# A change to a kernel

A Trainium2 kernel in Tile for eight cores. Each change is traced through the code before it is run; then its result is given, and at the end why.

## The inputs

From the reference program:

~~~python
kernel_name = 'mk_metaformer_d1_conv_nhwc512_r4_25d84a'
~~~

The reference program's inputs, by name, type and shape, before any split over the cores:

~~~text
x: bfloat16 [16, 16, 48, 128]
L0_conv_Wq: bfloat16 [128, 128]
L0_conv_Wk: bfloat16 [128, 128]
L0_conv_Wv: bfloat16 [128, 128]
L0_conv_Wo: bfloat16 [128, 128]
L0_conv_rel_pos_bias: bfloat16 [95, 8]
L0_conv_particle_rel_pos_bias: bfloat16 [31, 8]
L0_ffn_Wg: bfloat16 [128, 8]
L0_ffn_W1: bfloat16 [8, 128, 512]
L0_ffn_b1: bfloat16 [8, 512]
L0_ffn_W2: bfloat16 [8, 512, 128]
L0_ffn_b2: bfloat16 [8, 128]
~~~

## The kernel

This version passes the check below.

~~~python
import math
import concourse.bass as bass
import concourse.tile as tile
from concourse import mybir
from concourse.masks import make_identity
BF = mybir.dt.bfloat16
F32 = mybir.dt.float32
ALU = mybir.AluOpType
ACTF = mybir.ActivationFunctionType
NB = 2
T, N, C = 48, 16, 128
L = T * N
TL, TG = 6, 8
NI = 12
MASK = -1.0e30
def input_shard_spec():
    return {"x": (("core_a", "core_b", "hbm"), None, None, None)}
def kernel(tc: tile.TileContext, ins: dict, outs: list) -> None:
    nc = tc.nc
    x, out = ins["x"], outs[0]
    Wq, Wk, Wv, Wo = (ins["L0_conv_" + n] for n in ("Wq", "Wk", "Wv", "Wo"))
    rel, prel = ins["L0_conv_rel_pos_bias"], ins["L0_conv_particle_rel_pos_bias"]
    Wg, W1, b1, W2, b2 = (ins["L0_ffn_" + n] for n in ("Wg", "W1", "b1", "W2", "b2"))
    from contextlib import ExitStack
    with ExitStack() as ctx:
        const = ctx.enter_context(tc.sbuf_pool(name="const", bufs=1))
        work = ctx.enter_context(tc.sbuf_pool(name="work", bufs=2))
        ppool = ctx.enter_context(tc.sbuf_pool(name="ppool", bufs=6))
        hpool = ctx.enter_context(tc.sbuf_pool(name="hpool", bufs=1))
        spool = ctx.enter_context(tc.sbuf_pool(name="spool", bufs=1))
        ps_m = ctx.enter_context(tc.psum_pool(name="ps_m", bufs=1))
        ps_six = ctx.enter_context(tc.psum_pool(name="ps_six", bufs=1))
        def six_at(off):
            def view(shape, dtype=F32, name="six"):
                return ps_six.tile(shape, dtype, name=name, offset=4 * off)[:]
            return view
        m_count = [0]
        m_tags = [["m0", "m1"]]
        def m_tile(shape, dtype, name):
            m_count[0] += 1
            return ps_m.tile(shape, dtype, name=name, tag=m_tags[0][m_count[0] % len(m_tags[0])])
        halves = [True]
        def mm(out, lhsT, rhs, start=True, stop=True):
            for c0 in ((0, 64) if halves[0] else (0,)):
                c = slice(c0, c0 + 64) if halves[0] else slice(0, 128)
                nc.tensor.matmul(out[c], lhsT=lhsT[:, c], rhs=rhs, start=start, stop=stop, skip_group_check=True)
        def tp(out, in_, ident=None):
            ident = identity if ident is None else ident
            for c0 in ((0, 64) if halves[0] else (0,)):
                c = slice(c0, c0 + 64) if halves[0] else slice(0, 128)
                nc.tensor.transpose(out[c], in_[:, c], ident[:])
        ET = mybir.EngineType
        ctx.enter_context(tc.manual_schedule(engines={ET.PE, ET.Activation, ET.DVE, ET.Pool}))
        X = const.tile([128, NB, L], BF, name="X")
        def load_x(eng, b, c0=0, c1=TL * C):
            eng.dma_start(out=X[:, b, c0:c1], in_=x[b].rearrange("n (tg tl) c -> (n tg) (tl c)", tl=TL)[:, c0:c1])
        wq = const.tile([128, 128], BF, name="wq")
        wk = const.tile([128, 128], BF, name="wk")
        wv = const.tile([128, 128], BF, name="wv")
        Tt = const.tile([128, T, 8], BF, name="Tt")
        Pt = const.tile([128, N, 8], BF, name="Pt")
        ra, pa = rel[:, :], prel[:, :]
        def load_tables(eng, h0):
            eng.dma_start(out=Tt[h0 + 16:h0 + 64].rearrange("p t h -> p (t h)"),
                          in_=bass.AP(ra.tensor, ra.offset, [[8, 48], [1, 384]]))
            eng.dma_start(out=Pt[h0:h0 + 16].rearrange("p t h -> p (t h)"),
                          in_=bass.AP(pa.tensor, pa.offset, [[8, 16], [1, 128]]))
        load_x(nc.sync, 0, 0, 384)
        load_x(nc.sync, 0, 384, 768)
        eps1 = const.tile([128, 1], F32, name="eps1")
        Et = const.tile([128, T], BF, name="Et")
        En = const.tile([128, N], BF, name="En")
        maskc = const.tile([128, 4], F32, name="maskc")
        nc.vector.memset(eps1[:], 1e-6)
        for t_ in (Et, En, maskc):
            nc.vector.memset(t_[:], 1.0)
        warm = const.tile([128, 512], BF, name="warm")
        nc.vector.memset(warm[:], 0.0)
        nc.vector.memset(Tt[:], 0.0)
        nc.vector.memset(Pt[:], 0.0)
        load_tables(nc.sync, 64)
        nc.sync.dma_start(out=wk[:], in_=Wk[:, :])
        nc.sync.dma_start(out=wq[:], in_=Wq[:, :])
        nc.sync.dma_start(out=wv[:], in_=Wv[:, :])
        load_tables(nc.sync, 0)
        load_x(nc.sync, 1)
        woa = const.tile([128, 2, 128], BF, name="woa")
        wg = const.tile([128, 8], BF, name="wg")
        b2r = const.tile([128, 128], BF, name="b2r")
        w1 = const.tile([128, 8, 512], BF, name="w1")
        w1raw = const.tile([128, 8, 512], BF, name="w1raw")
        w1last = const.tile([128, 8, 512], BF, name="w1last")
        w2 = const.tile([128, 32, 128], BF, name="w2")
        w1f = w1[:].rearrange("p e f -> p (e f)")
        def late_loads():
            for a in range(4):
                nc.sync.dma_start(out=woa[32 * a:32 * a + 16, :, :],
                                  in_=Wo[:, :].rearrange("(g a e) c -> a e g c", g=2, a=4)[a])
            nc.sync.dma_start(out=wg[:], in_=Wg[:, :])
            nc.sync.dma_start(out=b2r[0:8], in_=b2[:, :])
            wl = W1[:, 127, :]
            nc.sync.dma_start(out=w1last[:], in_=bass.AP(wl.tensor, wl.offset, [[0, 128], [128 * 512, 8], [1, 512]]))
            for e in range(0, 8, 4):
                nc.sync.dma_start(out=w1raw[:, e:e + 4, :], in_=W1[e:e + 4].rearrange("e d f -> d e f"))
            for e in range(0, 8, 4):
                nc.sync.dma_start(out=w2[:, 4 * e:4 * e + 16, :],
                                  in_=W2[e:e + 4].rearrange("e (i p) d -> p (e i) d", p=128))
        mhalf = const.tile([128, 6], F32, name="mhalf")
        ebase = const.tile([128, 6], F32, name="ebase")
        sel4 = const.tile([128, 4], BF, name="sel4")
        onec = const.tile([128, 1], BF, name="onec")
        for t_ in (sel4, onec):
            nc.vector.memset(t_[:], 1.0)
        nc.vector.memset(b2r[:], 0.0)
        nc.vector.memset(mhalf[:], -0.5)
        nc.vector.memset(ebase[:], math.e)
        ident = identity = const.tile([128, 128], BF, name="ident")
        perm = const.tile([128, 128], BF, name="perm")
        def half_consts(h0):
            hs = slice(h0, h0 + 64)
            nc.gpsimd.affine_select(out=Et[hs], in_=Et[hs], pattern=[[1, T]],
                                    compare_op=ALU.is_equal, fill=0.0, base=-63, channel_multiplier=1)
            nc.gpsimd.affine_select(out=En[hs], in_=En[hs], pattern=[[1, N]],
                                    compare_op=ALU.is_equal, fill=0.0, base=-15, channel_multiplier=1)
        def head_mask(h0):
            m = maskc[h0:h0 + 64]
            nc.gpsimd.affine_select(out=m, in_=m, pattern=[[-16, 4]],
                                    compare_op=ALU.is_ge, fill=0.0, base=0, channel_multiplier=1)
            nc.gpsimd.affine_select(out=m, in_=m, pattern=[[16, 4]],
                                    compare_op=ALU.is_ge, fill=0.0, base=15, channel_multiplier=-1)
        def causal(h0):
            hs = slice(h0, h0 + 64)
            nc.gpsimd.affine_select(out=Tt[hs], in_=Tt[hs], pattern=[[-1, T], [0, 8]],
                                    compare_op=ALU.is_ge, fill=MASK, base=63, channel_multiplier=-1)
        QAt = [const.tile([128, 2, L], BF, name=f"qa{b}") for b in range(NB)]
        QA = [[QAt[b][:, g] for g in range(2)] for b in range(NB)]
        KBt = [const.tile([128, 2, 4, NI, 64], BF, name=f"kb{b}") for b in range(NB)]
        KB = [[KBt[b][:, g] for g in range(2)] for b in range(NB)]
        VB = [const.tile([128, NI, 4, 64], BF, name=f"vb{b}") for b in range(NB)]
        qrows = [slice(0, 64), slice(64, 128)]
        brows = [slice(64, 128), slice(0, 64)]
        def onehot_rows(copy, g, parts=(0, 1)):
            r = brows[g]
            o = QA[0][g][r].rearrange("p (t n) -> p t n", n=N)
            if 0 in parts:
                copy(out=o, in_=Et[r].unsqueeze(2).broadcast_to([64, T, N]))
            if 1 in parts:
                copy(out=o[0:16], in_=En[r][0:16].unsqueeze(1).broadcast_to([16, T, N]))
        def bias_rows(eng, g, i0, ni):
            r = brows[g]
            eng.tensor_tensor(
                out=KB[0][g][r, :, i0:i0 + ni, :].rearrange("p a i (tl n) -> p a (i tl) n", n=N),
                in0=Tt[r, 4 * i0:4 * (i0 + ni), 4 * g:4 * g + 4].rearrange("p t a -> p a t").unsqueeze(3).broadcast_to([64, 4, 4 * ni, N]),
                in1=Pt[r, :, 4 * g:4 * g + 4].rearrange("p n a -> p a n").unsqueeze(2).broadcast_to([64, 4, 4 * ni, N]),
                op=ALU.add)
        def vb_static(b, eng):
            for e_, i0 in zip(eng, (0, 6)):
                e_.memset(VB[b][:, i0:i0 + 6], 0.0)
        def vb_ones(b, eng):
            for a2 in range(2):
                eng.memset(VB[b][64 * a2:64 * a2 + 64, :, :, 32 * a2 + 16:32 * a2 + 17], 1.0)
        def ln_stats(src, tg, nt=TL):
            st = work.tile([128, nt, 6], F32, name="st", tag="st" + tg)
            mv = work.tile([128, nt, 2], F32, name="mv", tag="mv" + tg)
            for tl in range(nt):
                nc.vector.bn_stats(out=st[:, tl, :], in_=src[:, tl, :])
            for tl in range(nt):
                nc.vector.bn_aggr(out=mv[:, tl, :], in_=st[:, tl, :])
            return mv
        def ln_rstd(mv, eps, tg, nt=TL):
            rs = work.tile([128, nt], F32, name="rs", tag="rs" + tg)
            ve = work.tile([128, nt], F32, name="ve", tag="ve" + tg)
            nc.vector.tensor_scalar(out=ve[:], in0=mv[:, :, 1], scalar1=eps, scalar2=None, op0=ALU.add)
            nc.gpsimd.tensor_tensor(out=rs[:], in0=ve[:], in1=mhalf[:, 0:nt], op=ALU.pow)
            return rs
        def ln_apply(src, dst, mv, rs, tls=range(TL)):
            for tl in tls:
                nc.vector.tensor_scalar(out=dst[:, tl, :], in0=src[:, tl, :], scalar1=mv[:, tl, 0:1],
                                        scalar2=rs[:, tl:tl + 1], op0=ALU.subtract, op1=ALU.mult)
        def x_tok(b):
            return X[:, b, :].rearrange("p (tl c) -> p tl c", c=C)
        XT = [const.tile([128, L], BF, name=f"XT{b}") for b in range(NB)]
        kT = [const.tile([128, L], BF, name=f"kT{b}") for b in range(NB)]
        def make_xt(b, xn, after=None):
            pt = m_tile([128, TL, 128], BF, "pt")
            for tl in range(TL):
                tp(pt[:, tl, :], xn[:, tl, :], perm)
            if after is not None:
                after()
            xt_out(b, pt)
        def xt_out(b, pt):
            for h in range(2):
                nc.vector.tensor_copy(
                    XT[b][:].rearrange("c (tg tl n) -> c tl tg n", tl=TL, n=N)[:, :, 4 * h:4 * h + 4],
                    pt[:].rearrange("c tl (tg n) -> c tl tg n", n=N)[:, :, 4 * h:4 * h + 4])
        def proj(b, w, h, out=None):
            p = m_tile([128, 384], F32, "pj") if out is None else out
            mm(p, w, XT[b][:, 384 * h:384 * h + 384])
            return p
        def k_out(b, p, h, c0=0, c1=384):
            nc.vector.tensor_copy(kT[b][:, 384 * h + c0:384 * h + c1], p[:, c0:c1])
        def q_out(b, p, c0, n, g, eng):
            r = qrows[g]
            o, i = QA[b][g][r, c0:c0 + n], p[r, 0:n]
            if eng is nc.scalar:
                nc.scalar.mul(out=o, in_=i, mul=0.25)
            else:
                nc.vector.tensor_scalar(out=o, in0=i, scalar1=0.25, scalar2=None, op0=ALU.mult)
        def k_blocks(b, g, i0, ni, src=None, eng=nc.vector):
            r = qrows[g]
            for ua in range(4):
                src = kT[b] if src is None else src
                eng.tensor_scalar(out=KB[b][g][r, ua, i0:i0 + ni, :],
                                  in0=src[r, 64 * i0:64 * (i0 + ni)].rearrange("p (i k) -> p i k", k=64),
                                  scalar1=maskc[r, ua:ua + 1], scalar2=None, op0=ALU.mult)
        def v_proj(b, i0):
            pv = m_tile([128, 6, 4, 16], F32, "pv")
            for i in range(6):
                for a2 in range(2):
                    nc.tensor.matmul(pv[64 * a2:64 * a2 + 64, i], lhsT=XT[b][:, 64 * (i0 + i):64 * (i0 + i) + 64],
                                     rhs=wv[:].rearrange("c (p a e) -> c a p e", a=2, e=16)[:, a2],
                                     start=(i == 0), stop=(i == 5), skip_group_check=True)
            for a2 in range(2):
                r = slice(64 * a2, 64 * a2 + 64)
                nc.vector.tensor_copy(VB[b][r, i0:i0 + 6, :, 32 * a2:32 * a2 + 16], pv[r])
        last_exp = [None]
        NOSYNC = mybir.DependencyInfo(mybir.DependencyClass.NoSync, mybir.DependencyReason.DATA)
        pieces = []
        pos = 0
        for i in range(NI):
            for u in range(2):
                q = 64 * i
                while q < L:
                    n = min(512 - pos % 512, (512 if q < 512 else L) - q)
                    pieces.append((pos, n, i, u, q))
                    pos += n
                    q += n
        total = pos
        first_k, last_k = {}, {}
        ptiles = []
        for t0 in range(0, total, 1024):
            mine = [pc for pc in pieces if t0 <= pc[0] < t0 + 1024]
            lists = [[pc for pc in mine if pc[3] == u] for u in range(2)]
            av = []
            while any(lists):
                av += [l.pop(0) for l in lists if l]
            ptiles.append((t0, min(1024, total - t0), mine, av))
        for tile_ in ptiles:
            for pc in tile_[3]:
                key = (pc[3], pc[4] >= 512)
                first_k.setdefault(key, pc)
                last_k[key] = pc
        lo_end = max(j for j, t_ in enumerate(ptiles) for pc in t_[3] if pc[4] < 512)
        s_count = [0]
        def s_step(b, g, tile_):
            t0, w, mine, _ = tile_
            S = six_at(1024 * (s_count[0] % 2))([128, 1024])
            s_count[0] += 1
            P = ppool.tile([128, 1024], BF, name="P")
            for (p, n, i, u, q) in mine:
                for a2 in range(2):
                    rows = slice(64 * a2, 64 * a2 + 64)
                    nc.tensor.matmul(S[rows, p - t0:p - t0 + n], lhsT=KB[b][g][:, 2 * u + a2, i, :],
                                     rhs=QA[b][g][:, q:q + n], start=True, stop=True)
            last_exp[0] = nc.scalar.activation(out=P[:, :w], in_=S[:, :w], func=ACTF.Exp)
            return P
        def av_step(b, g, tile_, P, accs):
            t0, w, _, av = tile_
            for pc in av:
                p, n, i, u, q = pc
                hi = q >= 512
                q0 = q - 512 * hi
                nc.tensor.matmul(accs[hi][64 * u:64 * u + 64, q0:q0 + n], lhsT=VB[b][:, i, 2 * g + u, :],
                                     rhs=P[:, p - t0:p - t0 + n], start=first_k[(u, hi)] is pc,
                                     stop=last_k[(u, hi)] is pc, skip_group_check=True)
        YSt = [const.tile([128, 2, L], BF, name=f"ys{b}") for b in range(NB)]
        YS = [[YSt[b][:, g] for g in range(2)] for b in range(NB)]
        def attention_stream(order, stages):
            slots = [(b, g, j) for (b, g) in order for j in range(len(ptiles))]
            accs = {}
            pend = []
            def flush():
                b, g, j, P = pend.pop(0)
                if j == 0:
                    accs[(b, g)] = [six_at(2048)([128, 512]), six_at(2560)([128, 256])]
                a = accs[(b, g)]
                av_step(b, g, ptiles[j], P, a)
                if j == lo_end:
                    nc.vector.tensor_copy(YS[b][g][:, 0:512], a[0])
                if j == len(ptiles) - 1:
                    nc.vector.tensor_copy(YS[b][g][:, 512:768], a[1])
            for k, (b, g, j) in enumerate(slots):
                P = s_step(b, g, ptiles[j])
                pend.append((b, g, j, P))
                while len(pend) > (2 if k > 5 else 3) and not (pend[0][2] == 0 and len(pend) == 3 and k > 5):
                    flush()
                for f in stages.get(k, ()):
                    f()
            while pend:
                flush()
        flag = const.tile([1, NB], mybir.dt.int32, name="flag")
        okc = const.tile([128, NB], F32, name="okc")
        okb = const.tile([128, NB], BF, name="okb")
        SAFE = float(48 * 128)
        def check(b, lt):
            lf = lt[:].rearrange("p g j a -> p (g j a)")
            ge = work.tile([128, 48], F32, name="ge")
            nc.vector.tensor_scalar(out=ge[:], in0=lf, scalar1=1e-25, scalar2=None, op0=ALU.is_ge)
            ok = work.tile([128, 48], F32, name="ok")
            nc.vector.scalar_tensor_tensor(out=ok[:], in0=lf, scalar=1e30, in1=ge[:],
                                           op0=ALU.is_le, op1=ALU.mult, accum_out=okc[:, b:b + 1])
            nc.vector.tensor_copy(okb[:, b:b + 1], okc[:, b:b + 1])
        def count_bad(b):
            pc = m_tile([64, 1], F32, "pc")
            nc.tensor.matmul(pc[:], lhsT=okb[:, b:b + 1].broadcast_to([128, 64]), rhs=onec[:], start=True, stop=True)
            nc.vector.tensor_scalar(out=flag[:, b:b + 1], in0=pc[0:1], scalar1=-1.0, scalar2=SAFE, op0=ALU.mult, op1=ALU.add)
        selh = const.tile([4, 4, 64], BF, name="selh")
        def make_selh():
            nc.gpsimd.memset(selh[:], 1.0)
            nc.gpsimd.affine_select(out=selh[:], in_=selh[:], pattern=[[-1, 4], [0, 64]], compare_op=ALU.is_equal,
                                    fill=0.0, base=0, channel_multiplier=1)
        def attention_with_max(b, s_tile, acc_tile):
            kg = w1raw[:, 0:6, :].rearrange("p e f -> p (e f)").rearrange("p (a i k) -> p a i k", a=4, i=NI)
            vg = w1last[:, 0:3, :].rearrange("p e f -> p (e f)").rearrange("p (i g k) -> p i g k", i=NI, g=1)
            qg = w1last[:, 3:5, :].rearrange("p e f -> p (e f)")[:, 0:L].unsqueeze(1)
            with tc.For_i(0, 2, 1) as g:
                nc.vector.tensor_copy(qg, QAt[b][:, bass.ds(g, 1), :])
                nc.vector.tensor_copy(kg.rearrange("p a i k -> p (a i k)").unsqueeze(1),
                                      KBt[b][:].rearrange("p g a i k -> p g (a i k)")[:, bass.ds(g, 1), :])
                nc.vector.tensor_copy(vg, VB[b][:].rearrange("p i (g u) k -> p i g (u k)", u=2)[:, :, bass.ds(g, 1), :])
                mx = const.tile([128, 6, 4], F32, name="mx", tag="mx")
                nc.vector.memset(mx[:], -3.0e38)
                with tc.For_i(0, NI, 1) as i:
                    for j in range(6):
                        sp = s_tile([128, 4, 64], F32, "sp")
                        nc.tensor.matmul(sp[:], lhsT=qg[:, 0, 128 * j:128 * j + 128],
                                         rhs=kg[:, :, bass.ds(i, 1), :].rearrange("p a i k -> p a (i k)"),
                                         start=True, stop=True)
                        m1 = work.tile([128, 4], F32, name="m1")
                        nc.vector.tensor_reduce(out=m1[:], in_=sp[:], axis=mybir.AxisListType.X, op=ALU.max)
                        nc.vector.tensor_tensor(out=mx[:, j, :], in0=mx[:, j, :], in1=m1[:], op=ALU.max)
                nm = work.tile([128, 6, 4], BF, name="nm")
                nc.vector.tensor_scalar(out=nm[:], in0=mx[:], scalar1=-1.0, scalar2=None, op0=ALU.mult)
                pn = s_tile([4, L], BF, "pn")
                for j in range(6):
                    nc.tensor.transpose(pn[:, 128 * j:128 * j + 128], nm[:, j, :], ident[:])
                nmt = const.tile([4, L], BF, name="nmt", tag="nmt")
                nc.vector.tensor_copy(nmt[:], pn[:])
                ya = const.tile([128, L], F32, name="ya", tag="ya")
                nc.vector.memset(ya[:], 0.0)
                with tc.For_i(0, NI, 1) as i:
                    kbi = work.tile([128, 4, 64], BF, name="kbi")
                    nc.vector.tensor_copy(kbi[:], kg[:, :, bass.ds(i, 1), :].rearrange("p a i k -> p a (i k)"))
                    vbi = work.tile([128, 128], BF, name="vbi")
                    nc.vector.tensor_copy(vbi[:], vg[:, bass.ds(i, 1), 0, :].rearrange("p i k -> p (i k)"))
                    for q0 in (0, 384):
                        acc = acc_tile([128, 512], F32, "gacc")
                        for u in range(2):
                            S = s_tile([128, 512], F32, "fS")
                            P = work.tile([128, 384], BF, name="fP")
                            SS = work.tile([128, 384], F32, name="fSS")
                            nc.tensor.matmul(S[:, 0:384], lhsT=kbi[:, 2 * u:2 * u + 2, :].rearrange("p a k -> p (a k)"),
                                             rhs=qg[:, 0, q0:q0 + 384], start=True, stop=False)
                            nc.tensor.matmul(S[:, 0:384], lhsT=selh[:, 2 * u:2 * u + 2, :].rearrange("p a k -> p (a k)"),
                                             rhs=nmt[:, q0:q0 + 384], start=False, stop=True)
                            nc.vector.tensor_copy(SS[:], S[:, 0:384])
                            nc.scalar.activation(out=P[:], in_=SS[:], func=ACTF.Exp)
                            nc.tensor.matmul(acc[64 * u:64 * u + 64, 0:384], lhsT=vbi[:, 64 * u:64 * u + 64],
                                             rhs=P[:], start=True, stop=True, skip_group_check=True)
                        nc.vector.tensor_tensor(out=ya[:, q0:q0 + 384], in0=ya[:, q0:q0 + 384], in1=acc[:, 0:384], op=ALU.add)
                nc.vector.tensor_copy(YSt[b][:, bass.ds(g, 1), :].rearrange("p g l -> p (g l)"), ya[:])
        X1B = const.tile([128, NB, TL, C], F32, name="X1B")
        b2b = const.tile([128, 128], F32, name="b2b")
        two = const.tile([128, 128], BF, name="two")
        def b2_sum():
            pb2 = m_tile([128, 128], F32, "pb2")
            mm(pb2, two, b2r[:])
            nc.vector.tensor_copy(b2b[:], pb2[:])
        def fold_w1(e):
            nc.gpsimd.tensor_tensor(out=w1[:, e, :], in0=w1raw[:, e, :], in1=w1last[:, e, :], op=ALU.subtract)
            if e == 7:
                nc.sync.dma_start(out=w1[127:128], in_=b1[:, :].unsqueeze(0))
        tiles = [(b, tl) for b in range(NB) for tl in range(TL)]
        sizes = [2, 3, 3, 2, 1, 1]
        chunks = [tiles[sum(sizes[:k]):sum(sizes[:k + 1])] for k in range(len(sizes))]
        XA = [const.tile([128, C], F32, name=f"xa{h}") for h in range(2)]
        WT = [const.tile([128, 2, n, 128], BF, name=f"wt{c}") for c, n in enumerate(sizes)]
        RXs = [const.tile([128, 2, 6, 4, 32], BF, name=f"rx{b}") for b in range(NB)]
        Rs = {}
        def normalizers(b, s_tile=m_tile):
            lt = s_tile([128, 2, 6, 4], F32, "lt")
            for g in range(2):
                for j in range(6):
                    mm(lt[:, g, j, :], YS[b][g][:, 128 * j:128 * j + 128], sel4[:])
            check(b, lt)
            R = work.tile([128, 2, 6, 4], BF, name="R")
            with nc.allow_low_precision("softmax normalizer in bf16"):
                nc.vector.reciprocal(out=R[:], in_=lt[:])
            Rs[b] = R
        def spread(b):
            for g in range(2):
                nc.vector.tensor_copy(RXs[b][:, g], Rs[b][:, g].unsqueeze(3).broadcast_to([128, 6, 4, 32]))
        def fallback(b, s_tile, acc_tile):
            bad = nc.values_load(flag[0:1, b:b + 1], min_val=0, max_val=int(SAFE))
            with tc.If(bad > 0, preferred_fallthrough_block=False):
                was, halves[0] = halves[0], False
                attention_with_max(b, s_tile, acc_tile)
                normalizers(b, s_tile)
                spread(b)
                halves[0] = was
                if b == 1:
                    nc.scalar.activation(out=junk[:, 1:2], in_=eps1[:], func=ACTF.Gelu)
        onesr = const.tile([1, 1024], BF, name="onesr")
        def ones_rows():
            for c, n in enumerate(sizes):
                nc.sync.dma_start(out=WT[c][127:128].rearrange("p k j t -> p (k j t)"), in_=onesr[:, 0:256 * n])
        YN = [[const.tile([128, L], BF, name=f"yn{b}{g}") for g in range(2)] for b in range(NB)]
        def post_norm(b, waits):
            waits = iter(waits)
            for g in range(2):
                for j0 in (0, 3):
                    rb = m_tile([128, 384], F32, "rb")
                    for j in range(3):
                        mm(rb[:, 128 * j:128 * j + 128], RXs[b][:, g, j0 + j].rearrange("p a e -> p (a e)"), ident[:])
                    cs = slice(128 * j0, 128 * j0 + 384)
                    hv = lambda ap: ap.rearrange("p (tg tl n) -> p tg tl n", tl=TL, n=N)
                    nc.vector.tensor_tensor(
                        out=YN[b][g][:].rearrange("p (tl n tg) -> p tg tl n", tl=TL, n=N)[:, 4 * (j0 // 3):4 * (j0 // 3) + 4],
                        in0=hv(YS[b][g][:, cs]), in1=hv(rb[:]), op=ALU.mult)
                    yield next(waits)
        def post_tiles(b, tl0, nt, on_act):
            X1 = work.tile([128, nt, C], F32, name="X1")
            for t0 in range(0, nt, 2):
                po = m_tile([128, 2, C], F32, "po")
                for j in range(2):
                    for g in range(2):
                        mm(po[:, j, :], YN[b][g][:, 128 * (tl0 + t0 + j):128 * (tl0 + t0 + j) + 128], woa[:, g, :],
                           start=g == 0, stop=g == 1)
                nc.vector.tensor_tensor(out=X1[:, t0:t0 + 2, :],
                                        in0=X[:, b, :].rearrange("p (tl c) -> p tl c", c=C)[:, tl0 + t0:tl0 + t0 + 2, :],
                                        in1=po[:], op=ALU.add)
                if t0 + 2 < nt:
                    yield 1
            mv = ln_stats(X1, "b", nt)
            rs = ln_rstd(mv, 1e-5, "b", nt)
            nc.gpsimd.tensor_tensor(out=X1B[:, b, tl0:tl0 + nt], in0=X1[:],
                                    in1=b2b[:].unsqueeze(1).broadcast_to([128, nt, C]), op=ALU.add)
            yield 3 if on_act or b == 0 else 2
            xn2 = work.tile([128, nt, C], BF, name="xn2")
            ln_apply(X1, xn2, mv, rs, range(nt))
            yield 2 if nt > 2 else 1
            pt = m_tile([128, nt, 128], BF, "pt2")
            for j in range(nt):
                tp(pt[:, j, :], xn2[:, j, :])
            XT2 = work.tile([128, nt, 128], BF, name="XT2")
            nc.vector.tensor_copy(XT2[:], pt[:])
            yield 1
            pg = m_tile([128, nt, 8], F32, "pg")
            for j in range(nt):
                mm(pg[:, j, :], XT2[:, j, :], wg[:])
            m8 = work.tile([128, nt, 8], F32, name="m8")
            for j in range(nt):
                nc.vector.max(out=m8[:, j, :], in_=pg[:, j, :])
            d = work.tile([128, nt], F32, name="d")
            nc.vector.tensor_tensor(out=d[:], in0=m8[:, :, 1], in1=m8[:, :, 0], op=ALU.subtract)
            e = work.tile([128, nt], F32, name="e")
            if on_act:
                nc.scalar.activation(out=e[:], in_=d[:], func=ACTF.Exp)
            else:
                nc.gpsimd.tensor_tensor(out=e[:], in0=ebase[:, 0:nt], in1=d[:], op=ALU.pow)
                yield 2
            pp = work.tile([128, nt], F32, name="pp")
            nc.vector.tensor_scalar(out=d[:], in0=e[:], scalar1=1.0, scalar2=None, op0=ALU.add)
            nc.vector.reciprocal(out=pp[:], in_=d[:])
            wx = work.tile([128, nt, C], BF, name="wx")
            for j in range(nt):
                nc.vector.tensor_scalar(out=wx[:, j, :], in0=xn2[:, j, :], scalar1=pp[:, j:j + 1], scalar2=None, op0=ALU.mult)
            yield 2 if nt > 2 else 1
            pw = m_tile([128, nt, 128], BF, "pw")
            for j in range(nt):
                tp(pw[:, j, :], wx[:, j, :])
            last2 = (b, tl0) == (1, 4)
            if last2:
                for h in range(2):
                    q = slice(64 * h, 64 * h + 64)
                    w0, w1_ = (WT[4 + h][0:127, k, 0, :].rearrange("p (t q) -> p t q", t=2) for k in range(2))
                    nc.vector.tensor_copy(w0, pw[0:127, :, q])
                    nc.vector.tensor_tensor(out=w1_, in0=XT2[0:127, :, q], in1=w0, op=ALU.subtract)
                    for t in range(2):
                        nc.gpsimd.tensor_copy(XA[h][64 * t:64 * t + 64], X1B[q, b, 4 + t, :])
            for c, ch in enumerate(chunks):
                js = [j for j, (bb, tl) in enumerate(ch) if bb == b and tl0 <= tl < tl0 + nt]
                if js and not last2:
                    j, n, o = js[0], len(js), ch[js[0]][1] - tl0
                    nc.vector.tensor_copy(WT[c][0:127, 0, j:j + n, :], pw[0:127, o:o + n, :])
                    nc.vector.tensor_tensor(out=WT[c][0:127, 1, j:j + n, :], in0=XT2[0:127, o:o + n, :],
                                            in1=WT[c][0:127, 0, j:j + n, :], op=ALU.subtract)
            yield 1
        def chain(*gens):
            for g_ in gens:
                yield from g_
        def stepper(gen):
            wait = [0]
            def step():
                if wait[0] > 0:
                    wait[0] -= 1
                if wait[0] == 0:
                    wait[0] = next(gen, 10 ** 9)
            return step
        def out_chunk(c, acc):
            ch, nt = chunks[c], sizes[c]
            if c >= 4:
                return out_half(c - 4, acc)
            runs = []
            for j, (b, tl) in enumerate(ch):
                if runs and runs[-1][1] == b:
                    runs[-1][3] += 1
                else:
                    runs.append([j, b, tl, 1])
            O = const.tile([128, nt, C], BF, name=f"O{c}")
            for j, b, tl, n in runs:
                nc.vector.tensor_tensor(out=O[:, j:j + n, :], in0=acc[:, j:j + n, :],
                                        in1=X1B[:, b, tl:tl + n, :], op=ALU.add)
            every = const.tile([128, 8, nt, C], BF, name=f"every{c}")
            ev = every[:].rearrange("p r j c -> p r (j c)")
            with tc.collective(replica_groups=[list(range(8))], shared_outs=[every[:]], sems=1) as cc:
                (recv,) = cc.sems
                cc.remote_dma_broadcast_einops(ev, O[:].rearrange("p j c -> p (j c)"), remote_sem=recv, repeat="R p f -> S p R f")
                cc.wait_inc(recv, 16, acquire=[every[:]])
            for j, b, tl, n in runs:
                ov = out[:, :, :, :].rearrange("(r b) n (tg tl) c -> b (n tg) r tl c", b=2, tl=TL)[b]
                nc.sync.dma_start(out=ov[:, :, tl:tl + n, :].rearrange("p r tl c -> p r (tl c)"),
                                  in_=every[:, :, j:j + n, :].rearrange("p r j c -> p r (j c)"))
        def out_half(h, acc):
            O = const.tile([128, C], BF, name=f"Oh{h}")
            nc.vector.tensor_tensor(out=O[:], in0=acc[:, 0, :], in1=XA[h][:], op=ALU.add)
            every = const.tile([64, 8, 2, C], BF, name=f"everyh{h}")
            ev = every[:].rearrange("p r t c -> p r (t c)")
            with tc.collective(replica_groups=[list(range(8))], shared_outs=[every[:]], sems=1) as cc:
                (recv,) = cc.sems
                cc.remote_dma_broadcast_einops(ev, O[:], remote_sem=recv, repeat="R (t p) f -> S p R (t f)", sizes={"t": 2})
                cc.wait_inc(recv, 16, acquire=[every[:]])
            ov = out[:, :, :, :].rearrange("(r b) n (tg tl) c -> b (n tg) r tl c", b=2, tl=TL)[1]
            nc.sync.dma_start(out=ov[64 * h:64 * h + 64, :, 4:6, :].rearrange("p r tl c -> p r (tl c)"), in_=ev)
        K_CHECK = 13
        WIDE = 16
        LAG = 4
        def ffn_stream(pre_check, guard, stages, pools):
            segs = [(c, h) for c in range(len(sizes)) for h in range(32)]
            units = []
            for cnt in [2] * 16 + [2] * 32 + [3] * 10 + [4] + [6] * 9 + [4, 3, 1]:
                units.append(segs[:cnt])
                segs = segs[cnt:]
            assert not segs
            cols = [[0] for _ in units]
            for k, u in enumerate(units):
                for c, h in u:
                    cols[k].append(cols[k][-1] + 256 * sizes[c])
            n = len(units)
            accs = {}
            Hs, HSs = {}, {}
            switched = [False]
            def front(k):
                G = pools(k)([128, cols[k][-1]], F32, "G")
                for i, (c, h) in enumerate(units[k]):
                    wv_ = WT[c][:].rearrange("p k j t -> p (k j t)")
                    q, q2 = cols[k][i:i + 2]
                    while q < q2:
                        q1 = min(512 * (q // 512 + 1), q2)
                        nc.tensor.matmul(G[:, q:q1], lhsT=w1f[:, 128 * h:128 * h + 128],
                                         rhs=wv_[:, q - cols[k][i]:q1 - cols[k][i]], start=True, stop=True, skip_group_check=True)
                        q = q1
                return nc.scalar.activation(out=Hs[k][:], in_=G[:], func=ACTF.Gelu)
            def middle(k):
                if k == n - 1:
                    return
                for c in sorted({c for c, h in units[k]}):
                    mine = [i for i, (c_, h) in enumerate(units[k]) if c_ == c]
                    q, q2, w = cols[k][mine[0]], cols[k][mine[-1] + 1], 128 * sizes[c]
                    hv = Hs[k][:, q:q2].rearrange("p (h k t) -> p h k t", k=2, t=w)
                    nc.vector.tensor_tensor(out=HSs[k][:, q // 2:q2 // 2].rearrange("p (h t) -> p h t", t=w),
                                            in0=hv[:, :, 0, :], in1=hv[:, :, 1, :], op=ALU.add)
            def back(k):
                for s_, (c, h) in enumerate(units[k]):
                    nt = sizes[c]
                    if h == 0:
                        accs[c] = ps_m.tile([128, nt, 128], F32, name="facc", tag="m0" if c % 2 else "m1")
                        was, m_tags[0] = m_tags[0], ["m1" if c % 2 else "m0"]
                        switched[0] = was != m_tags[0]
                    for j in range(nt):
                        q = cols[k][s_] + 128 * j
                        q_sum = cols[k][s_] // 2 + 128 * j
                        terms = ([Hs[k][:, q:q + 128], Hs[k][:, q + 128 * nt:q + 128 * nt + 128]] if k == n - 1
                                 else [HSs[k][:, q_sum:q_sum + 128]])
                        for i, t in enumerate(terms):
                            nc.tensor.matmul(accs[c][:, j, :], lhsT=t, rhs=w2[:, h, :], start=(h == 0 and j == 0),
                                             stop=(h == 31 and j == nt - 1 and i == len(terms) - 1), skip_group_check=True)
                    if h == 31:
                        out_chunk(c, accs[c])
            for k in range(n + LAG):
                if k < n:
                    Hs[k] = hpool.tile([128, cols[k][-1]], BF, name="H", offset=2048 * (k % 4) if k < WIDE else 3072 * ((k - WIDE) % 3))
                    gi = front(k)
                    if k == 0:
                        tc.add_manual_dep(gi.ins, last_exp[0].ins.name, NOSYNC, reason="one table switch")
                if 0 <= k - 2 < n:
                    HSs[k - 2] = spool.tile([128, cols[k - 2][-1] // 2], BF, name="HS",
                                             offset=(1024 if k - 2 < WIDE else 1536) * ((k - 2) % 4))
                    middle(k - 2)
                if 0 <= k - LAG < n:
                    back(k - LAG)
                if k < len(pre_check):
                    pre_check[k]()
                if k == K_CHECK:
                    guard()
                for k0, step in stages:
                    if k >= k0 and not switched[0]:
                        step()
                switched[0] = False
        junk = work.tile([128, 2], F32, name="junk")
        nc.scalar.activation(out=junk[:, 0:1], in_=eps1[:], func=ACTF.Sqrt)
        half_consts(64)
        half_consts(0)
        head_mask(0)
        nc.gpsimd.memset(perm[:], 1.0)
        nc.gpsimd.affine_select(out=perm[:].rearrange("p (tg n) -> p tg n", n=N), in_=perm[:].rearrange("p (tg n) -> p tg n", n=N),
                                pattern=[[-1, TG], [-8, N]], compare_op=ALU.is_equal, fill=0.0, base=0, channel_multiplier=1)
        vb_static(0, (nc.vector, nc.gpsimd))
        causal(64)
        bias_rows(nc.gpsimd, 0, 0, 4)
        fill_ps = six_at(1024)([128, 256])
        def warm_up(k, n=256):
            for _ in range(k):
                nc.tensor.matmul(fill_ps[:, 0:n], lhsT=warm[:, 0:128], rhs=warm[:, 0:n], start=True, stop=True)
        warm_up(76, 72)
        onehot_rows(nc.scalar.copy, 0)
        onehot_rows(nc.vector.tensor_copy, 1, (0,))
        xn0 = work.tile([128, TL, C], BF, name="xn", tag="xn")
        sd0 = work.tile([128, TL], F32, name="sd0")
        rs0 = work.tile([128, TL], F32, name="rs0")
        nm0 = work.tile([128, 2], F32, name="nm0")
        mv0 = []
        for h in range(2):
            hs = slice(3 * h, 3 * h + 3)
            mv0.append(ln_stats(x_tok(0)[:, hs], f"0{h}", 3))
            nc.scalar.activation(out=sd0[:, hs], in_=mv0[h][:, :, 1], func=ACTF.Sqrt, bias=eps1[:, 0:1])
        for h in range(2):
            hs = slice(3 * h, 3 * h + 3)
            last = 3 * h + 2
            nc.vector.reciprocal(out=rs0[:, hs], in_=sd0[:, hs])
            nc.vector.scalar_tensor_tensor(out=nm0[:, h:h + 1], in0=mv0[h][:, 2, 0:1], scalar=-1.0,
                                           in1=rs0[:, last:last + 1], op0=ALU.mult, op1=ALU.mult)
            for tl in (3 * h, 3 * h + 1):
                nc.vector.tensor_scalar(out=xn0[:, tl, :], in0=x_tok(0)[:, tl, :], scalar1=mv0[h][:, tl - 3 * h, 0:1],
                                        scalar2=rs0[:, tl:tl + 1], op0=ALU.subtract, op1=ALU.mult)
            nc.scalar.activation(out=xn0[:, last, :], in_=x_tok(0)[:, last, :], func=ACTF.Identity,
                                 scale=rs0[:, last:last + 1], bias=nm0[:, h:h + 1])
        nc.scalar.activation(out=junk[:, 1:2], in_=eps1[:], func=ACTF.Exp)
        onehot_rows(nc.vector.tensor_copy, 1, (1,))
        vb_ones(0, nc.vector)
        make_xt(0, xn0, after=lambda: warm_up(1))
        pq0 = six_at(2048)([128, 384])
        pq1 = six_at(2560)([128, 384])
        proj(0, wq, 0, out=pq0)
        pk0 = proj(0, wk, 0)
        proj(0, wq, 1, out=pq1)
        pk1 = proj(0, wk, 1)
        warm_up(2)
        k_blocks(0, 0, 0, 2, src=pk0)
        q_out(0, pq0, 0, 384, 0, nc.scalar)
        q_out(0, pq1, 384, 384, 0, nc.scalar)
        q_out(0, pq1, 384, 384, 1, nc.scalar)
        k_out(0, pk0, 0)
        bias_rows(nc.gpsimd, 0, 4, 3)
        bias_rows(nc.gpsimd, 0, 7, 3)
        bias_rows(nc.gpsimd, 0, 10, 2)
        head_mask(64)
        causal(0)
        for i0 in (6, 9):
            bias_rows(nc.gpsimd, 1, i0, 3)
        nc.gpsimd.memset(woa[:], 0.0)
        late_loads()
        def static_b1():
            for g in range(2):
                nc.sync.dma_start(out=QA[1][g][brows[g]], in_=QA[0][g][brows[g]])
                nc.sync.dma_start(out=KB[1][g][brows[g]], in_=KB[0][g][brows[g]])
        def pool_consts():
            nc.gpsimd.memset(ident[:], 1.0)
            nc.gpsimd.affine_select(out=ident[:], in_=ident[:], pattern=[[-1, 128]], compare_op=ALU.is_equal,
                                    fill=0.0, base=0, channel_multiplier=1)
            nc.gpsimd.affine_select(out=sel4[:], in_=sel4[:], pattern=[[-32, 4]],
                                    compare_op=ALU.is_equal, fill=0.0, base=-16, channel_multiplier=1)
            nc.gpsimd.memset(two[:], 2.0)
            nc.gpsimd.memset(onesr[:], 1.0)
            make_selh()
        st = {}
        def b1_xn(tls):
            if "xn" not in st:
                st["xn"] = work.tile([128, TL, C], BF, name="xn", tag="xn")
            ln_apply(x_tok(1), st["xn"], st["mv"], st["rs"], tls)
        def b1_xt(h):
            if h == 0:
                st["pt"] = m_tile([128, TL, 128], BF, "pt")
            for tl in range(3 * h, 3 * h + 3):
                tp(st["pt"][:, tl, :], st["xn"][:, tl, :], perm)
            if h == 1:
                xt_out(1, st["pt"])
        def b1_stats():
            mv = ln_stats(x_tok(1), "a")
            st.update(mv=mv, rs=ln_rstd(mv, 1e-6, "a"))
        def b1_q(h):
            p = proj(1, wq, h)
            for g in range(2):
                q_out(1, p, 384 * h, 384, g, nc.vector)
        step0 = stepper(chain(post_norm(0, (1, 1, 1, 2)), post_tiles(0, 0, 4, True)))
        slots = {
            0: [lambda: k_blocks(0, 0, 2, 4), lambda: q_out(0, pq0, 0, 384, 1, nc.vector)],
            1: [lambda: v_proj(0, 0)],
            2: [lambda: k_out(0, pk1, 1), lambda: k_blocks(0, 0, 6, 6)],
            3: [lambda: v_proj(0, 6)],
            4: [lambda: bias_rows(nc.vector, 1, 0, 3), lambda: k_blocks(0, 1, 0, 3)],
            5: [b1_stats, pool_consts, lambda: (vb_static(1, (nc.gpsimd, nc.gpsimd)), vb_ones(1, nc.gpsimd))],
            6: [lambda: bias_rows(nc.vector, 1, 3, 3), lambda: k_blocks(0, 1, 3, 3)],
            8: [lambda: b1_xn(range(0, 3))],
            9: [lambda: b1_xn(range(3, 6))],
            11: [lambda: b1_xt(0)],
            12: [lambda: b1_xt(1), lambda: k_blocks(0, 1, 6, 6), static_b1, ones_rows],
            13: [lambda: k_out(1, proj(1, wk, 0), 0), lambda: k_blocks(1, 0, 0, 6)],
            14: [lambda: k_out(1, proj(1, wk, 1), 1), lambda: k_blocks(1, 0, 6, 6, eng=nc.gpsimd)],
            15: [lambda: b1_q(0)],
            16: [lambda: b1_q(1)],
            18: [lambda: v_proj(1, 0)],
            19: [lambda: v_proj(1, 6)],
            20: [b2_sum],
        }
        for e in range(8):
            slots.setdefault(20 + e, []).append(lambda e=e: fold_w1(e))
        slots.setdefault(22, []).append(lambda: normalizers(0))
        slots.setdefault(23, []).extend([lambda: count_bad(0), lambda: spread(0)])
        def tagged(pool, tag):
            return lambda shape, dtype, name: pool.tile(shape, dtype, name=name, tag=tag)
        slots.setdefault(24, []).append(lambda: fallback(0, tagged(ps_m, "m1"), tagged(ps_m, "m0")))
        for k in range(25, 40):
            slots.setdefault(k, []).append(step0)
        slots[27].append(lambda: k_blocks(1, 1, 0, 6))
        slots[28].append(lambda: k_blocks(1, 1, 6, 6))
        attention_stream([(0, 0), (0, 1), (1, 0), (1, 1)], slots)
        for _ in range(12):
            step0()
        halves[0] = False
        m_tags[0] = ["m0"]
        def g_tile(k):
            if k < WIDE:
                return six_at(1024 * (k % 3))
            return six_at(1536 * ((k + 1) % 2))
        step1 = stepper(chain(post_norm(1, (2, 2, 2, 2)), *[post_tiles(1, t0, 2, False) for t0 in (0, 2, 4)]))
        ffn_stream([lambda: None] * 9 + [lambda: normalizers(1), lambda: None, lambda: None, lambda: (count_bad(1), spread(1))],
                   lambda: fallback(1, tagged(ps_m, "m0"), six_at(2048)),
                   [(3, stepper(post_tiles(0, 4, 2, False))), (K_CHECK + 1, step1)], g_tile)
~~~

## The check

Each version is built for the chip and then run in the instruction-level simulator with its race detector on. The run must end, and the outputs must be finite and agree with the reference within bounds. A version can fail by a data race, a semaphore race, a deadlock, NaN or inf, wrong values, a read of memory that it has not written, or a refusal by the build. The simulator fills memory that was never written with NaN and refuses most reads of bytes that still belong to an earlier tile. Tile gives a tile its slot at its first write; tiles of one tag take their slots in the order in which the code first writes them, while other ready work may be reordered; a deadlock over slots is found when the kernel is built.

## Change 1, to the kernel above

~~~diff
--- before.py
+++ after.py
@@ -542,7 +542,7 @@
                 cc.wait_inc(recv, 16, acquire=[every[:]])
             ov = out[:, :, :, :].rearrange("(r b) n (tg tl) c -> b (n tg) r tl c", b=2, tl=TL)[1]
             nc.sync.dma_start(out=ov[64 * h:64 * h + 64, :, 4:6, :].rearrange("p r tl c -> p r (tl c)"), in_=ev)
-        K_CHECK = 13
+        K_CHECK = 15
         WIDE = 16
         LAG = 4
         def ffn_stream(pre_check, guard, stages, pools):
@@ -753,7 +753,7 @@
             if k < WIDE:
                 return six_at(1024 * (k % 3))
             return six_at(1536 * ((k + 1) % 2))
-        step1 = stepper(chain(post_norm(1, (2, 2, 2, 2)), *[post_tiles(1, t0, 2, False) for t0 in (0, 2, 4)]))
+        step1 = stepper(chain(post_norm(1, (1, 1, 1, 1)), *[post_tiles(1, t0, 2, False) for t0 in (0, 2, 4)]))
         ffn_stream([lambda: None] * 9 + [lambda: normalizers(1), lambda: None, lambda: None, lambda: (count_bad(1), spread(1))],
                    lambda: fallback(1, tagged(ps_m, "m0"), six_at(2048)),
                    [(3, stepper(post_tiles(0, 4, 2, False))), (K_CHECK + 1, step1)], g_tile)
~~~

### Trace

1. The hunks.
 - Hunk 1: `K_CHECK` goes from 13 to 15. It moves `guard()` (fallback(1): tag m0, `six_at(2048)`, flag, YSt[1], RXs[1]) and the start of `step1`, `K_CHECK + 1`, from k=14 to k=16.
 - Hunk 2: the `post_norm(1, ...)` waits go from 2 to 1 each. This touches the timing of the rb tiles and of every later step of `post_tiles(1, ...)`: m0/m1, WT[2..5], XA, X1B.

2. Units. `[2] * 16` gives k=0..15 to chunk 0. `[2] * 32` gives 16..31 to chunk 1 and 32..47 to chunk 2. Ten threes give 48..57 to chunk 3, and unit 58 mixes the last two segments of chunk 3 with two of chunk 4. Sixes run from 59, with chunk 5 from 64; 4, 3 and 1 end at 70, so n=71. back(k) runs at loop index k+4, so facc changes bank at 4 (chunk 0, m1), 20 (chunk 1, m0), 36 (chunk 2, m1), 52 (chunk 3, m0), 62 (chunk 4, m1) and 68 (chunk 5, m0).

3. Does the guard at k=15 meet an occupied m0? At k=15 back(11) is still chunk 0, whose accumulator is `tag="m0" if c % 2 else "m1"`, i.e. m1. m0 is not taken by facc until k=20. The fallback's s_tile in m0 therefore waits only for closed tiles: count_bad's `pc` at k=12 and the last m0 tile of the stage that starts at k=3.

4. Does gacc at `six_at(2048)` overwrite a live G? G(14) has 14%3=2, so it covers floats 2048..3071, and gacc [128,512] lies on its first bank. The Gelu that reads G(14) was issued in front(14), before the guard, so that tile's reader already exists and its release precedes gacc's first write. G(15) is at 0 and is not overlapped. The following front(16) uses 1536*((17)%2)=1536, with 2*768=1536 floats up to 3071. It is written after the If in program order, so the overlap becomes a wait with no cycle.

5. Are the guard's inputs ready? `pre_check` has 13 entries: index 9 is normalizers(1), index 12 is `(count_bad(1), spread(1))`. The flag and RXs[1] are written at k=12, before k=15. `step1` first reads RXs[1] and YS[1] at k=16, after any rewrite by the fallback. The trailing Gelu activation on junk for b==1 is still inside the If.

6. The stage from k=3, post_tiles(0,4,2): the yields 3,1,1,2,1 put its calls at 3, 6, 7, 8, 10, 11. WT[1] and the b=0 column of WT[2] are done at 11, before front(16). That hunk leaves it alone.

7. `step1` by hand. rb segments run at k=16, 17, 18, 19, each yielding 1. At k=20, back(16) changes `m_tags` to m1, sets `switched`, and no step runs. post_tiles(1,0) starts at 21. With the waits of 2 it was 14, 16, 18, then 21 for the fourth segment, and 23 for the start. The new start is two earlier, despite the later guard.

8. Is a WT read before it is written?
 - post_tiles(1,0): 21, 23, 24, 25, 27, 28. WT[2] is written at 28; front(32) is the first reader.
 - post_tiles(1,2): 29, 31, 32, 33, 35, then 36 is skipped, so 37. WT[3] is written at 37; front(48) reads.
 - post_tiles(1,4): 38, 40, 41, 42, 44, 45. WT[4], WT[5] and XA are written at 45; front(58) and front(64) read.
 All precede their readers. X1B for b=1 is written at 21, 29 and 38, ahead of out_chunk(2) at k=51.

9. Could the fourth rb at k=19, the last m0 tile before facc(1), deadlock? At k=19 back(15) runs out_chunk(0) on m1 first; then rb is written by PE and read by the DVE multiply in the same step, before `yield next(waits)`. facc(1) at k=20 waits for that multiply, which waits only for work coded earlier. The po tile at k=21 takes m1 and waits for out_chunk(0)'s DVE read, already issued. No m tile stays open across a yield, so neither bank is held over the switch.

10. Is the wait list long enough? Four rb segments take four `next(waits)` and the tuple has four entries. YN[1][0] and YN[1][1] are both complete at k=19, before the first `po` matmul at 21. X1, xn2 and the other work tiles are used in sequence by one generator, as the k=3 generator ended at 11; two buffers suffice.

11. Weighing. No write falls behind its reader and the deadlines of step 8 gain slack. The riskiest new access is gacc over G(14), closed by the Gelu already issued in front(14). The forecast is that the version passes.

Verdict before the run: it passes the check (chance of passing: 95 in 100).

### Result

The version passed the check.

## Why change 1 passed

A near version read memory that it had not written, or went out of bounds:

~~~text
concourse.bass_interp.WorkerFailure: Worker process crashed during simulation: 1 (exit code 1), 2 (exit code 1), 3 (exit code 1), 4 (exit code 1), 5 (exit code 1), 7 (exit code 1), 8 (exit code 1)
Worker 1 raised RuntimeError: Attempt to read data for sbuf tensor wt2_186 (id: 53) accessed memory that's partially uninitialized
(The other workers' errors are in this exception's `raised`, and on stderr.)
~~~

From that version to this one:

~~~diff
--- before.py
+++ after.py
@@ -754,5 +754,5 @@
                 return six_at(1024 * (k % 3))
             return six_at(1536 * ((k + 1) % 2))
-        step1 = stepper(chain(post_norm(1, (2, 2, 2, 2)), *[post_tiles(1, t0, 2, False) for t0 in (0, 2, 4)]))
+        step1 = stepper(chain(post_norm(1, (1, 1, 1, 1)), *[post_tiles(1, t0, 2, False) for t0 in (0, 2, 4)]))
         ffn_stream([lambda: None] * 9 + [lambda: normalizers(1), lambda: None, lambda: None, lambda: (count_bad(1), spread(1))],
                    lambda: fallback(1, tagged(ps_m, "m0"), six_at(2048)),
~~~

The place most easily broken is `WT[2]`. Unit 32 is the first of chunk 2, so `front(32)` reads all of `WT[2]`, and the `stages` steps run after `front(k)` in the same trip. Chunk 2 holds tiles (0,5), (1,0) and (1,1); the last two are written only by the last step of `post_tiles(1, 0, ...)`. That step must therefore fall at k=31 or earlier.

Here `K_CHECK + 1` is 16, and waits `(1, 1, 1, 1)` put the four rb segments at 16, 17, 18 and 19. k=20 is skipped because `switched` is set. The tile steps run at 21, 23, 24, 25, 27 and 28, so the write is in place four trips early.

With `(2, 2, 2, 2)` and the same guard, the segments fall at 16, 18, 21 and 23, and the tile steps at 25, 27, 28, 29, 31 and 32. The write at 32 is coded after `front(32)`. That fits the message: `wt2_186` "partially uninitialized", since the (0,5) columns and the ones row were already there. The message does not name the reader, but the code leaves only one. Besides the matmuls of `front`, only the subtraction in `post_tiles` reads `WT[2]`, and it reads columns written just before it. The fronts of later trips are coded after the write at 32, so the reader is `front(32)`.

The earlier passing kernel kept the waits of 2 but started at 14, so its write fell at 30. The deciding rule, from the code, is that a tile must be written in program order before its first reader; a step of the reader's own trip is too late, since `front(k)` is coded ahead of the steps.

On a chip. No chip run of this version is shown, and a pass in the simulator leaves that open.

The trace in hindsight. Step 8 decided it, on the schedule of step 7: `WT[2]` written at 28, first read by `front(32)`. Recounted, the later deadlines also hold: `WT[3]` at 37 against 48, and `WT[4]`, `WT[5]` at 45 against 58 and 64. Step 11 names gacc over G(14) as the riskiest access, yet the near version broke at `WT[2]`, which steps 7 and 8 had closed; the trace did not compute what the later guard does with the old waits. The pass settles the doubts of steps 4 and 9 about building without a cycle. No step rested on left-out lines.

To carry over. When a constant that sets the first trip of a stepped generator is moved later, recount each trip, skipped ones included, up to the write that a later stage needs, and require it strictly before the trip whose front part, coded ahead of the steps, reads it.
